# A change to a kernel

A Trainium2 kernel in Tile for eight cores. Each change is traced through the code before it is run; then its result is given, and at the end why.

## The reference

~~~python
import numpy as np
import jax
import jax.numpy as jnp
def _softmax(x, axis=-1):
    return jax.nn.softmax(x, axis=axis)
def _gelu(x):
    return jax.nn.gelu(x, approximate=True)
def _silu(x):
    return jax.nn.silu(x)
def _sigmoid(x):
    return jax.nn.sigmoid(x)
def _layernorm(x, axis=-1, eps=1e-05):
    m = jnp.mean(x, axis=axis, keepdims=True)
    v = jnp.var(x, axis=axis, keepdims=True)
    return (x - m) / jnp.sqrt(v + eps)
def _scatter_add(tgt, idx, src, axis=0):
    return tgt.at[idx].add(src)
def _segment_sum(src, seg, n):
    return jax.ops.segment_sum(src, seg, n)
kernel_name = 'mk_cond_resid_d2_seqx_r4_da0455'
def setup_float32(seed: int=0):
    np.random.seed(seed)
    _w = jnp.asarray
    def _rec_inputs():
        import jax
        import jax.numpy as jnp
        _rk = jax.random.key(0)
        x = -0.000125 + 0.9999 * jax.random.normal(jax.random.fold_in(_rk, 1), (2, 1024, 256), jnp.float32)
        _lenS = 1024 - jax.random.randint(jax.random.fold_in(_rk, 7), (2,), 0, max(1, 1024 // 4) + 1, jnp.int32)
        _lenS2 = 1024 - jax.random.randint(jax.random.fold_in(_rk, 8), (2,), 0, max(1, 1024 // 4) + 1, jnp.int32)
        cond_1024 = -0.00493535 + 1.00056 * jax.random.normal(jax.random.fold_in(_rk, 11), (2, 256), jnp.float32)
        return (x, cond_1024)
    x, cond_1024 = _rec_inputs()
    def _L0_cond_setup():
        import jax, jax.numpy as jnp
        import numpy as np
        import math
        N, T, D, H = (64, 128, 256, 256)
        key = jax.random.key(0)
        k1, k2, k3, k4 = jax.random.split(key, 4)
        x = jax.random.normal(k1, (N, T, D), dtype=jnp.float32)
        h0 = jax.random.normal(k2, (N, H), dtype=jnp.float32)
        Wx = jax.random.normal(k3, (D, 4 * H), dtype=jnp.float32) / math.sqrt(D)
        Wh = jax.random.normal(k4, (H, 4 * H), dtype=jnp.float32) / math.sqrt(H)
        b = jnp.zeros((4 * H,), dtype=jnp.float32)
        return {'x': x, 'h0': h0, 'Wx': Wx, 'Wh': Wh, 'b': b}
    _L0_cond_all = _L0_cond_setup()
    _L0_cond_in = {k: v for k, v in _L0_cond_all.items() if k in ('Wx', 'Wh', 'b')}
    del _L0_cond_all
    def _L1_cond_setup():
        import jax, jax.numpy as jnp
        import numpy as np
        D_MODEL = 256
        D_FF = 1024
        N_EXPERTS = 8
        TOP_K = 2
        N_SHARED = 2
        B, T = (4, 512)
        key = jax.random.key(0)
        ks = jax.random.split(key, 9)
        Hs = D_FF // 2
        Hr = D_FF // 4
        inp = {'x': jax.random.normal(ks[0], (B, T, D_MODEL), dtype=jnp.float32), 't_emb': jax.random.normal(ks[1], (B, D_MODEL), dtype=jnp.float32), 'W_router': 0.01 * jax.random.normal(ks[2], (N_EXPERTS, 2 * D_MODEL), dtype=jnp.float32), 'router_bias': jnp.zeros((N_EXPERTS,), dtype=jnp.float32), 's_w1': 0.02 * jax.random.normal(ks[3], (N_SHARED, Hs, D_MODEL), dtype=jnp.float32), 's_w3': 0.02 * jax.random.normal(ks[4], (N_SHARED, Hs, D_MODEL), dtype=jnp.float32), 's_w2': 0.02 * jax.random.normal(ks[5], (N_SHARED, D_MODEL, Hs), dtype=jnp.float32), 'r_w1': 0.02 * jax.random.normal(ks[6], (N_EXPERTS, Hr, D_MODEL), dtype=jnp.float32), 'r_w2': 0.02 * jax.random.normal(ks[7], (N_EXPERTS, D_MODEL, Hr), dtype=jnp.float32)}
        return inp
    _L1_cond_all = _L1_cond_setup()
    _L1_cond_in = {k: v for k, v in _L1_cond_all.items() if k in ('W_router', 'router_bias', 's_w1', 's_w3', 's_w2', 'r_w1', 'r_w2')}
    del _L1_cond_all
    return {'x': x, 'cond_1024': cond_1024, 'L0_cond_Wx': _L0_cond_in['Wx'], 'L0_cond_Wh': _L0_cond_in['Wh'], 'L0_cond_b': _L0_cond_in['b'], 'L1_cond_W_router': _L1_cond_in['W_router'], 'L1_cond_router_bias': _L1_cond_in['router_bias'], 'L1_cond_s_w1': _L1_cond_in['s_w1'], 'L1_cond_s_w3': _L1_cond_in['s_w3'], 'L1_cond_s_w2': _L1_cond_in['s_w2'], 'L1_cond_r_w1': _L1_cond_in['r_w1'], 'L1_cond_r_w2': _L1_cond_in['r_w2']}
def reference_float32(x, cond_1024, L0_cond_Wx, L0_cond_Wh, L0_cond_b, L1_cond_W_router, L1_cond_router_bias, L1_cond_s_w1, L1_cond_s_w3, L1_cond_s_w2, L1_cond_r_w1, L1_cond_r_w2):
    import jax
    import jax.numpy as jnp
    def _L0_cond_ref(x, h0, Wx, Wh, b):
        import jax, jax.numpy as jnp
        import numpy as np
        import math
        N, T, D, H = (64, 128, 256, 256)
        Hdim = h0.shape[1]
        c0 = jnp.zeros_like(h0)
        xW = jnp.einsum('ntd,dk->tnk', x, Wx) + b
        def step(carry, xw_t):
            prev_h, prev_c = carry
            a = xw_t + prev_h @ Wh
            i = jax.nn.sigmoid(a[:, :Hdim])
            f = jax.nn.sigmoid(a[:, Hdim:2 * Hdim])
            o = jax.nn.sigmoid(a[:, 2 * Hdim:3 * Hdim])
            g = jnp.tanh(a[:, 3 * Hdim:])
            next_c = f * prev_c + i * g
            next_h = o * jnp.tanh(next_c)
            return ((next_h, next_c), next_h)
        _, hs = jax.lax.scan(step, (h0, c0), xW)
        return jnp.transpose(hs, (1, 0, 2))
    def _L1_cond_ref(x, t_emb, W_router, router_bias, s_w1, s_w3, s_w2, r_w1, r_w2):
        import jax, jax.numpy as jnp
        import numpy as np
        D_MODEL = 256
        D_FF = 1024
        N_EXPERTS = 8
        TOP_K = 2
        N_SHARED = 2
        B, T = (4, 512)
        Bn, Tn, C = x.shape
        N = Bn * Tn
        x_flat = x.reshape(N, C)
        t_flat = jnp.broadcast_to(t_emb[:, None, :], (Bn, Tn, C)).reshape(N, C)
        shared_out = jnp.zeros_like(x_flat)
        for e in range(N_SHARED):
            h = jax.nn.silu(x_flat @ s_w1[e].T) * (x_flat @ s_w3[e].T)
            shared_out = shared_out + h @ s_w2[e].T
        shared_out = shared_out / N_SHARED
        router_in = jnp.concatenate([x_flat, t_flat], axis=-1)
        s = jax.nn.sigmoid((router_in @ W_router.T).astype(jnp.float32))
        sel_scores = s + router_bias
        _, topk_idx = jax.lax.top_k(sel_scores, TOP_K)
        s_sel = jnp.take_along_axis(s, topk_idx, axis=1)
        denom = jnp.sum(s_sel, axis=1, keepdims=True)
        gates = jnp.where(denom > 1e-09, s_sel / (denom + 1e-09), 1.0 / TOP_K).astype(x.dtype)
        gates_full = jnp.sum(jax.nn.one_hot(topk_idx, N_EXPERTS, dtype=x.dtype) * gates[..., None], axis=1)
        routed_out = jnp.zeros_like(x_flat)
        for e in range(N_EXPERTS):
            h = jax.nn.gelu(x_flat @ r_w1[e].T, approximate=False)
            routed_out = routed_out + h @ r_w2[e].T * gates_full[:, e:e + 1]
        out = (shared_out + routed_out) / (N_SHARED + TOP_K)
        return out.reshape(Bn, Tn, C)
    x = x + _L0_cond_ref(x, cond_1024, L0_cond_Wx, L0_cond_Wh, L0_cond_b)
    x = x + _L1_cond_ref(x, cond_1024, L1_cond_W_router, L1_cond_router_bias, L1_cond_s_w1, L1_cond_s_w3, L1_cond_s_w2, L1_cond_r_w1, L1_cond_r_w2)
    return x
_drawn_inputs = setup_float32
def setup_float32(seed=0):
    import zlib
    import numpy as np
    out = dict(_drawn_inputs(seed))
    spreads = {'L0_cond_b': (0.0, 0.1), 'L1_cond_router_bias': (0.0, 0.737)}
    factors = {'cond_1024': 8.0,
     'L1_cond_W_router': 8.0,
     'L1_cond_s_w1': 8.0,
     'L1_cond_s_w3': 8.0,
     'L1_cond_s_w2': 8.0,
     'L1_cond_r_w1': 5.933,
     'L1_cond_r_w2': 5.759}
    for name, (base, spread) in spreads.items():
        noise = np.random.default_rng([zlib.crc32(name.encode()), seed]).standard_normal(out[name].shape)
        drawn = base * np.exp(spread * noise) if base else spread * noise
        out[name] = jnp.asarray(drawn.astype(out[name].dtype))
    for name, factor in factors.items():
        out[name] = (out[name] * factor).astype(out[name].dtype)
    return out
def setup_inputs():
    return {k: jnp.asarray(v).astype(jnp.bfloat16) for k, v in setup_float32(0).items()}
def reference(**inputs):
    out = reference_float32(**{k: v.astype(jnp.float32) for k, v in inputs.items()})
    return jax.tree.map(lambda v: v.astype(jnp.bfloat16), out)
~~~

## The kernel

This version passes the check below.

~~~python
import concourse.bass as bass
from concourse import mybir
from concourse.masks import make_identity
AF = mybir.ActivationFunctionType
OP = mybir.AluOpType
F32 = mybir.dt.float32
BF = mybir.dt.bfloat16
K = 6
LOW = 4
W = 20
NBS = (74, 74, 64, 64)
STARTS = (0, 74, 148, 212)
NBLK = 4
NT = 276
NEG = -29952.0
ALL = ("core_a", "core_b", "hbm")
GROUP = [list(range(8))]
def input_shard_spec():
    return {
        "L1_cond_r_w1": (ALL, None, None),
        "L1_cond_r_w2": (ALL, None, None),
        "L1_cond_s_w1": ("core_a", ("core_b", "hbm"), None),
        "L1_cond_s_w3": ("core_a", ("core_b", "hbm"), None),
        "L1_cond_s_w2": ("core_a", None, ("core_b", "hbm")),
    }
def kernel(tc, ins, outs):
    nc = tc.nc
    out = outs[0][:, :, :]
    ins = {k: v[tuple(slice(None) for _ in v.shape)] for k, v in ins.items()}
    x = ins["x"].flatten_outer_dims()
    cond = ins["cond_1024"]
    ET = mybir.EngineType
    spid = nc.sync.partition_id()
    own = nc.s_assert_within(spid * 256, 0, 1792, skip_runtime_bounds_check_because="rank is 0 to 7")
    with (
        tc.sbuf_pool(name="sb", bufs=1) as sb,
        tc.psum_pool(name="ps", bufs=1) as pp,
    ):
        def bank(i, dt=F32):
            return pp.tile([128, 512 if dt == F32 else 1024], dt, name=f"bank{i}", tag=f"p{i}")
        xs = sb.tile([128, 2, 256], BF, name="xs")
        xs2 = sb.tile([W, 256], BF, name="xs2")
        wx = sb.tile([128, 2, 1024], BF, name="wx")
        wh = sb.tile([128, 2, 1024], BF, name="wh")
        cT = sb.tile([128, 2], BF, name="cT")
        wxv = ins["L0_cond_Wx"].rearrange("(k p) m -> p k m", p=128)
        whv = ins["L0_cond_Wh"].rearrange("(k p) m -> p k m", p=128)
        dum = sb.tile([1, 1], F32, name="dum")
        nc.gpsimd.memset(dum[:], 0.0)
        c2 = sb.tile([128, 2, 2], BF, name="c2")
        with tc.manual_schedule(engines={ET.Activation}):
            nc.scalar.dma_start(out=wx[:, :, 0:512], in_=wxv[:, :, 0:512])
            with nc.allow_non_contiguous_dma(reason="512 elements"):
                nc.scalar.dma_start(out=c2[:].rearrange("p b k -> p (b k)"), in_=cond.flatten().rearrange("(j p) -> p j", p=128))
            nc.scalar.activation(out=dum[:], in_=dum[:], func=AF.Sigmoid)
        warm = sb.tile([128, 512], BF, name="warm")
        nc.vector.memset(warm[:], 0.0)
        bw = sb.tile([128, 1024], BF, name="bw")
        nc.vector.memset(bw[:], 0.0)
        nc.vector.memset(bw[32:33, 256:512], NEG)
        nc.vector.memset(bw[64:65, 512:768], NEG)
        nc.scalar.dma_start(out=bw[0:1, :], in_=ins["L0_cond_b"][None, :])
        nc.sync.dma_start(out=xs[:], in_=x[bass.ds(own, 256), :].rearrange("(t p) d -> p t d", p=128))
        off = ((spid % 4 + 3) // 4) * W
        row0 = nc.s_assert_within(spid * 256 - off, 0, 1792, skip_runtime_bounds_check_because="rank is 0 to 7")
        nc.sync.dma_start(out=xs2[:], in_=x[bass.ds(row0, W), :])
        nc.sync.dma_start(out=wx[:, :, 512:1024], in_=wxv[:, :, 512:1024])
        nc.sync.dma_start(out=wh[:], in_=whv)
        vpid = nc.vector.partition_id()
        rw1 = sb.tile([128, 2, 256], BF, name="rw1")
        rw2 = sb.tile([128, 2, 256], BF, name="rw2")
        sw1 = sb.tile([128, 256], BF, name="sw1")
        sw3 = sb.tile([128, 256], BF, name="sw3")
        sw2 = sb.tile([128, 2, 128], BF, name="sw2")
        nc.sync.dma_start(out=rw1[:], in_=ins["L1_cond_r_w1"].rearrange("o (k p) d -> p (o k) d", p=128))
        nc.sync.dma_start(out=rw2[:], in_=ins["L1_cond_r_w2"].rearrange("o (k p) d -> p (o k) d", p=128))
        nc.sync.dma_start(out=sw1[:], in_=ins["L1_cond_s_w1"].flatten_outer_dims())
        nc.sync.dma_start(out=sw3[:], in_=ins["L1_cond_s_w3"].flatten_outer_dims())
        nc.sync.dma_start(out=sw2[:], in_=ins["L1_cond_s_w2"].rearrange("o (k p) h -> p (o k) h", p=128))
        wr = sb.tile([8, 512], BF, name="wr")
        nc.sync.dma_start(out=wr[:], in_=ins["L1_cond_W_router"])
        rb = sb.tile([128, 8], BF, name="rb")
        nc.sync.dma_start(out=rb[:], in_=ins["L1_cond_router_bias"].partition_broadcast(128))
        ident = sb.tile([128, 128], BF, name="ident")
        make_identity(nc, ident[:])
        pw0 = bank(7)
        for _ in range(8):
            nc.tensor.matmul(pw0[:], lhsT=warm[:, 0:128], rhs=warm[:], start=True, stop=True)
        first8 = sb.tile([128, 8], F32, name="first8")
        nc.vector.memset(first8[:], 0.0)
        nc.vector.memset(first8[:, 0:1], 1.0)
        nc.vector.memset(first8[:, 4:5], 1.0)
        rr = [sb.tile([128, 96], BF, name=f"rr{i}") for i in range(2)]
        for i in range(2):
            nc.vector.memset(rr[i][:], 0.0)
            nc.vector.memset(rr[i][0:1, :], 1.0)
        nc.vector.tensor_copy(out=rr[0][32:33, W:W + 1], in_=first8[32:33, bass.ds(vpid, 1)])
        nc.vector.tensor_copy(out=rr[0][64:65, W - 1:W], in_=first8[64:65, bass.ds(vpid, 1)])
        h0T = sb.tile([128, 2], BF, name="h0T")
        order = {ET.PE, ET.Activation, ET.DVE}
        xT = sb.tile([128, 2, NT], BF, name="xT")
        with tc.manual_schedule(engines=order):
            for k in range(2):
                pX = bank(6 + k, BF)
                ks = slice(k * 128, (k + 1) * 128)
                for t in range(2):
                    nc.tensor.transpose(pX[:, W + t * 128:W + (t + 1) * 128], xs[:, t, ks], ident[:])
                nc.tensor.transpose(pX[:, 0:W], xs2[:, ks], ident[:W, :W])
                if k == 0:
                    nc.vector.tensor_copy(out=xT[:, k, :], in_=pX[:, 0:NT])
                else:
                    nc.scalar.copy(out=xT[:, k, :], in_=pX[:, 0:NT])
            nc.vector.tensor_copy(out=cT[:].rearrange("p (o k) -> p o k", o=1), in_=c2[:, bass.ds(vpid // 4, 1), :])
            nc.vector.tensor_scalar(out=h0T[:], in0=cT[:], scalar1=first8[:, bass.ds(vpid, 1)], scalar2=None, op0=OP.mult)
        mine = sb.tile([128, 14 * 128], BF, name="mine")
        every = sb.tile([128, 8, 14 * 128], BF, name="every")
        wrT = sb.tile([128, 4, 8], BF, name="wrT")
        blocks = []
        for k in range(2):
            for j in range(2):
                blocks.append(rw1[:, j, k * 128:(k + 1) * 128])
        for k in range(2):
            for j in range(2):
                blocks.append(rw2[:, j, k * 128:(k + 1) * 128])
        for src in (sw1, sw3):
            for k in range(2):
                blocks.append(src[:, k * 128:(k + 1) * 128])
        for j in range(2):
            blocks.append(sw2[:, j, :])
        def prep(g):
            if g == 4:
                pR = bank(6, BF)
                for k in range(4):
                    nc.tensor.transpose(pR[:, k * 8:(k + 1) * 8], wr[:, k * 128:(k + 1) * 128], ident[:8, :8])
                nc.vector.tensor_copy(out=wrT[:].rearrange("p a b -> p (a b)"), in_=pR[:, 0:32])
                with tc.collective(replica_groups=GROUP, shared_outs=[every[:]], sems=1) as cc:
                    (recv,) = cc.sems
                    inc = cc.remote_dma_broadcast_einops(every[:], mine[:], remote_sem=recv, repeat="R p f -> S p R f")
                    cc.wait_inc(recv, inc, acquire=[every[:]])
                return
            pW = bank(7 - g % 2, BF)
            lo, hi = (0, 4, 8, 11)[g], (4, 8, 11, 14)[g]
            for j in range(lo, hi):
                nc.tensor.transpose(pW[:, (j - lo) * 128:(j - lo + 1) * 128], blocks[j], ident[:])
            nc.vector.tensor_copy(out=mine[:, lo * 128:hi * 128], in_=pW[:, 0:(hi - lo) * 128])
        pb_ = [bank(b) for b in range(6)]
        def chunk(b, m):
            if m < 6:
                return pb_[b], m * NBS[b]
            return pb_[4 + b // 2], (b % 2) * 2 * NBS[0] + (m - 6) * NBS[b]
        def opens(b, m):
            return m == 0 or (m == 6 and b in (0, 2))
        hl = [sb.tile([128, 2, NT], BF, name=f"hl{i}") for i in range(2)]
        hb = [sb.tile([128, 2, NT], F32, name=f"hb{i}") for i in range(2)]
        db = [sb.tile([128, 2, NT + 1], BF, name=f"db{i}") for i in range(2)]
        for d in db:
            nc.vector.memset(d[:, :, 0:1], 0.0)
        tl = {}
        for nm, w, lead in (("gi", 2, 0), ("gg", 2, 0), ("fo", 4, 1), ("uu", 2, 1), ("tch", 2, 0)):
            for b in range(NBLK):
                for dt in (BF, F32):
                    tl[nm, b, dt] = sb.tile([128, w, NBS[b] + lead], dt, name=f"{nm}{b}{'l' if dt == BF else 'f'}")
        cb = [sb.tile([128, 2, NBS[b] + 1], F32, name=f"cb{b}") for b in range(NBLK)]
        for dt in (BF, F32):
            for b in range(NBLK):
                nc.gpsimd.memset(tl["fo", b, dt][:, 0:2, 0:1], 0.0)
            nc.gpsimd.memset(tl["uu", 0, dt][:, :, 0:1], 0.0)
        def hist(it):
            return hl[it % 2] if it <= LOW else hb[it % 2]
        def mms(it, b):
            c0, n = STARTS[b], NBS[b]
            chs = (6, 7, 0, 1, 2, 3, 4, 5) if it > 1 or b else (0, 1, 2, 3, 6, 7, 4, 5)
            for m in chs:
                pt, p0 = chunk(b, m)
                o_ap = pt[:, p0:p0 + n]
                ms = slice(m * 128, (m + 1) * 128)
                if it == 1:
                    for k in range(2):
                        nc.tensor.matmul(o_ap, lhsT=wx[:, k, ms], rhs=xT[:, k, c0:c0 + n], start=(k == 0 and opens(b, m)), stop=False, skip_group_check=True)
                    nc.tensor.matmul(o_ap, lhsT=bw[:, ms], rhs=rr[min(b, 1)][:, 0:n], start=False, stop=False, skip_group_check=True)
                else:
                    d = db[(it - 1) % 2]
                    for k in range(2):
                        nc.tensor.matmul(o_ap, lhsT=wh[:, k, ms], rhs=d[:, k, c0:c0 + n], start=False, stop=(it == K and k == 1), skip_group_check=True)
        def initial_hidden():
            for m in (6, 7, 0, 1, 2, 3, 4, 5):
                pt, p0 = chunk(0, m)
                for k in range(2):
                    nc.tensor.matmul(pt[:, p0 + W:p0 + W + 1], lhsT=wh[:, k, m * 128:(m + 1) * 128], rhs=h0T[:, k:k + 1], start=False, stop=False, skip_group_check=True)
        def gates_act(it, b):
            n = NBS[b]
            dt = BF if it <= LOW else F32
            gi, gg, fo = (tl[nm, b, dt] for nm in ("gi", "gg", "fo"))
            pg, p0 = chunk(b, 6)
            nc.scalar.activation(out=gg[:], in_=pg[:, p0:p0 + 2 * n].rearrange("p (a n) -> p a n", a=2), func=AF.Tanh)
            nc.scalar.activation(out=gi[:], in_=pb_[b][:, 0:2 * n].rearrange("p (a n) -> p a n", a=2), func=AF.Sigmoid)
            nc.scalar.activation(out=fo[:, :, 1:], in_=pb_[b][:, 2 * n:6 * n].rearrange("p (a n) -> p a n", a=4), func=AF.Sigmoid)
        def update(it, b):
            n = NBS[b]
            dt = BF if it <= LOW else F32
            gi, gg, fo, uu = (tl[nm, b, dt] for nm in ("gi", "gg", "fo", "uu"))
            nc.vector.tensor_tensor(out=uu[:, :, 1:], in0=gi[:], in1=gg[:], op=OP.mult)
        def carry(it, b):
            uu = tl["uu", b, BF if it <= LOW else F32]
            if b > 0:
                nc.gpsimd.tensor_copy(out=uu[:, :, 0:1], in_=cb[b - 1][:, :, NBS[b - 1]:NBS[b - 1] + 1])
        def scan(it, b):
            dt = BF if it <= LOW else F32
            fo, uu = tl["fo", b, dt], tl["uu", b, dt]
            nc.vector.tensor_tensor_scan(out=cb[b][:].rearrange("p a n -> p (a n)"), data0=fo[:, 0:2, :].rearrange("p a n -> p (a n)"), data1=uu[:].rearrange("p a n -> p (a n)"), initial=0.0, op0=OP.mult, op1=OP.add)
        x2 = sb.tile([128, 2, 256], BF, name="x2")
        def back_act(it, b):
            nc.scalar.activation(out=tl["tch", b, BF if it <= LOW else F32][:], in_=cb[b][:, :, 1:], func=AF.Tanh)
        def hidden(it, b):
            c0, n = STARTS[b], NBS[b]
            dt = BF if it <= LOW else F32
            fo, tch = tl["fo", b, dt], tl["tch", b, dt]
            h = hist(it)[:, :, c0:c0 + n]
            if it == 1:
                dn = db[it % 2][:, :, c0 + 1:c0 + n + 1]
                nc.vector.tensor_tensor(out=dn, in0=fo[:, 2:4, 1:], in1=tch[:], op=OP.mult)
                nc.gpsimd.tensor_copy(out=h, in_=dn)
            else:
                nc.vector.tensor_tensor(out=h, in0=fo[:, 2:4, 1:], in1=tch[:], op=OP.mult)
        def delta(it, b):
            c0, n = STARTS[b], NBS[b]
            h = hist(it)[:, :, c0:c0 + n]
            if it == 1:
                return
            if it < K:
                (nc.gpsimd if it == K - 1 else nc.vector).tensor_tensor(out=db[it % 2][:, :, c0 + 1:c0 + n + 1], in0=h, in1=hist(it - 1)[:, :, c0:c0 + n], op=OP.subtract)
            else:
                lo = max(c0, W)
                src = (xT[:, :, lo:c0 + n], hist(it)[:, :, lo:c0 + n])
                (nc.vector if b else nc.gpsimd).tensor_tensor(out=x2[:, :, lo - W:c0 + n - W], in0=src[0], in1=src[1], op=OP.add)
        slots = [(it, b) for it in range(1, K + 1) for b in range(NBLK)]
        iota = sb.tile([128, 8], F32, name="iota")
        for e in range(8):
            nc.gpsimd.memset(iota[:, e:e + 1], float(e))
        iota_b = iota[:].rearrange("p (o e) -> p o e", o=1).to_broadcast([128, 2, 8])
        s = sb.tile([128, 2, 8], F32, name="s")
        th = sb.tile([128, 2, 8], F32, name="th")
        gates = sb.tile([128, 2, 8], F32, name="gates")
        hall = sb.tile([128, 2, 8, 128], BF, name="hall")
        fin = [sb.tile([128, 256], BF, name=f"fin{t}") for t in range(2)]
        allf = [sb.tile([128, 8, 256], BF, name=f"allf{t}") for t in range(2)]
        nb = [0]
        def rot():
            b_ = (0, 1, 7, 2, 3, 4)[nb[0] % 6]
            nb[0] += 1
            return bank(b_)
        def first_layer(dst, t, srcs):
            for q, pair in enumerate(srcs):
                for k in range(2):
                    nc.tensor.matmul(dst[:, q * 128:(q + 1) * 128], lhsT=pair[k], rhs=x2[:, k, t * 128:(t + 1) * 128], start=(q == 0 and k == 0), stop=(k == 1), skip_group_check=True)
        def shared(t, g):
            pa, pb = rot(), rot()
            first_layer(pa, t, [[every[:, r, (8 + k) * 128:(9 + k) * 128] for k in range(2)] for r in range(4 * g, 4 * g + 4)])
            first_layer(pb, t, [[every[:, r, (10 + k) * 128:(11 + k) * 128] for k in range(2)] for r in range(4 * g, 4 * g + 4)])
            sl = sb.tile([128, 512], BF, name=f"sl{t}{g}")
            nc.scalar.activation(out=sl[:], in_=pa[:], func=AF.Silu)
            nc.vector.scalar_tensor_tensor(out=hall[:, t, 4 * g:4 * g + 4, :].rearrange("p a n -> p (a n)"), in0=pb[:], scalar=0.125, in1=sl[:], op0=OP.mult, op1=OP.mult)
        hhi = sb.tile([128, 2, 256], BF, name="hhi")
        hlo = sb.tile([128, 2, 256], BF, name="hlo")
        def router_known():
            for t in range(2):
                o_ap = pr[:, t * 8:(t + 1) * 8]
                for k in range(2):
                    nc.tensor.matmul(o_ap, lhsT=cT[:, k:k + 1].to_broadcast([128, 128]), rhs=wrT[:, 2 + k, :], start=(t == 0 and k == 0), stop=False, skip_group_check=True)
                for k in range(2):
                    nc.tensor.matmul(o_ap, lhsT=xT[:, k, W + t * 128:W + (t + 1) * 128], rhs=wrT[:, k, :], start=False, stop=False, skip_group_check=True)
        def split(t):
            ts = slice(W + t * 128, W + (t + 1) * 128)
            d = slice(t * 128, (t + 1) * 128)
            nc.gpsimd.tensor_copy(out=hhi[:, :, d], in_=hist(K)[:, :, ts])
            nc.gpsimd.tensor_tensor(out=hlo[:, :, d], in0=hist(K)[:, :, ts], in1=hhi[:, :, d], op=OP.subtract)
        def router(t):
            o_ap = pr[:, t * 8:(t + 1) * 8]
            for i, src in enumerate((hhi, hlo)):
                for k in range(2):
                    nc.tensor.matmul(o_ap, lhsT=src[:, k, t * 128:(t + 1) * 128], rhs=wrT[:, k, :], start=False, stop=(i == 1 and k == 1), skip_group_check=True)
        def gate():
            nc.scalar.activation(out=th[:].rearrange("p a b -> p (a b)"), in_=pr[:, 0:16], func=AF.Tanh, scale=0.5)
            nc.vector.tensor_scalar(out=s[:], in0=th[:], scalar1=0.5, scalar2=0.5, op0=OP.mult, op1=OP.add)
            sel = sb.tile([128, 2, 8], F32, name="sel")
            nc.vector.tensor_tensor(out=sel[:], in0=s[:], in1=rb[:].rearrange("p (o e) -> p o e", o=1).to_broadcast([128, 2, 8]), op=OP.add)
            mx = sb.tile([128, 2, 8], F32, name="mx")
            ix = sb.tile([128, 2, 8], mybir.dt.uint32, name="ix")
            for t in range(2):
                nc.vector.max(out=mx[:, t, :], in_=sel[:, t, :])
            for t in range(2):
                nc.vector.max_index(out=ix[:, t, :], in_max=mx[:, t, :], in_values=sel[:, t, :])
            ixf = sb.tile([128, 2, 2], F32, name="ixf")
            nc.vector.tensor_copy(out=ixf[:], in_=ix[:, :, 0:2])
            m0 = sb.tile([128, 2, 8], F32, name="m0")
            m1 = sb.tile([128, 2, 8], F32, name="m1")
            g = nc.gpsimd
            nc.vector.tensor_tensor(out=m0[:], in0=iota_b, in1=ixf[:, :, 0:1].to_broadcast([128, 2, 8]), op=OP.is_equal)
            nc.vector.tensor_tensor(out=m1[:], in0=iota_b, in1=ixf[:, :, 1:2].to_broadcast([128, 2, 8]), op=OP.is_equal)
            g.tensor_tensor(out=m0[:], in0=m0[:], in1=m1[:], op=OP.add)
            g.tensor_tensor(out=s[:], in0=s[:], in1=m0[:], op=OP.mult)
            d4 = sb.tile([128, 2, 4], F32, name="d4")
            d2 = sb.tile([128, 2, 2], F32, name="d2")
            den = sb.tile([128, 2, 1], F32, name="den")
            g.tensor_tensor(out=d4[:], in0=s[:, :, 0:4], in1=s[:, :, 4:8], op=OP.add)
            g.tensor_tensor(out=d2[:], in0=d4[:, :, 0:2], in1=d4[:, :, 2:4], op=OP.add)
            g.tensor_tensor(out=den[:], in0=d2[:, :, 0:1], in1=d2[:, :, 1:2], op=OP.add)
            r = sb.tile([128, 2, 1], F32, name="r")
            g.tensor_scalar(out=r[:], in0=den[:], scalar1=1e-9, scalar2=None, op0=OP.add)
            ok = sb.tile([128, 2, 1], F32, name="ok")
            g.tensor_scalar(out=ok[:], in0=den[:], scalar1=1e-9, scalar2=0.25, op0=OP.is_gt, op1=OP.mult)
            half = sb.tile([128, 2, 1], F32, name="half")
            g.tensor_scalar(out=half[:], in0=ok[:], scalar1=-0.5, scalar2=0.125, op0=OP.mult, op1=OP.add)
            g.tensor_tensor(out=m0[:], in0=m0[:], in1=half[:].to_broadcast([128, 2, 8]), op=OP.mult)
            return m0, r, ok
        def gate2(m0, r, ok):
            g = nc.gpsimd
            ri = sb.tile([128, 2, 1], F32, name="ri")
            nc.vector.reciprocal(out=ri[:], in_=r[:])
            g.tensor_tensor(out=r[:], in0=ri[:], in1=ok[:], op=OP.mult)
            g.tensor_tensor(out=s[:], in0=s[:], in1=r[:].to_broadcast([128, 2, 8]), op=OP.mult)
            g.tensor_tensor(out=gates[:], in0=s[:], in1=m0[:], op=OP.add)
        ges = {}
        def routed(t, g):
            ph = rot()
            first_layer(ph, t, [[every[:, e, k * 256 + j * 128:k * 256 + (j + 1) * 128] for k in range(2)] for e in (2 * g, 2 * g + 1) for j in range(2)])
            ge = sb.tile([128, 2, 2, 128], BF, name=f"ge{t}{g}")
            nc.scalar.activation(out=ge[:].rearrange("p e j n -> p (e j n)"), in_=ph[:], func=AF.Gelu)
            ges[t, g] = ge
        def base(t):
            o_ap = po[:, t * 256:(t + 1) * 256]
            for k in range(2):
                nc.tensor.matmul(o_ap[:, k * 128:(k + 1) * 128], lhsT=x2[:, k, t * 128:(t + 1) * 128], rhs=ident[:], start=(t == 0 and k == 0), stop=False, skip_group_check=True)
            for r in range(8):
                nc.tensor.matmul(o_ap, lhsT=hall[:, t, r, :], rhs=every[:, r, 12 * 128:14 * 128], start=False, stop=(r == 7), skip_group_check=True)
            nc.scalar.copy(out=base_sb[t][:], in_=o_ap)
        base_sb = [sb.tile([128, 256], F32, name=f"base{t}") for t in range(2)]
        acc = {}
        def second(t, g):
            py2 = rot()
            for i in range(2):
                e = 2 * g + i
                for j in range(2):
                    nc.tensor.matmul(py2[:, i * 256:(i + 1) * 256], lhsT=ges[t, g][:, i, j, :], rhs=every[:, e, 512 + j * 256:512 + (j + 1) * 256], start=(i == 0 and j == 0), stop=(j == 1), skip_group_check=True)
            for i in range(2):
                e = 2 * g + i
                y, ge = py2[:, i * 256:(i + 1) * 256], gates[:, t, e:e + 1]
                a = acc[t, e] = sb.tile([128, 256], F32, name=f"acc{t}{e}")
                if e in (0, 1, 3):
                    nc.scalar.activation(out=a[:], in_=y, func=AF.Copy, scale=ge)
                    if e:
                        nc.gpsimd.tensor_tensor(out=a[:], in0=a[:], in1=acc[t, {1: 0, 3: 1}[e]][:], op=OP.add)
                    continue
                if e == 6:
                    a5 = sb.tile([128, 256], F32, name=f"acc{t}35")
                    nc.vector.tensor_tensor(out=a5[:], in0=acc[t, 3][:], in1=acc[t, 5][:], op=OP.add)
                    prev = a5
                else:
                    prev = {2: base_sb[t], 4: acc.get((t, 2)), 5: acc.get((t, 4)), 7: acc.get((t, 6))}[e]
                nc.vector.scalar_tensor_tensor(out=fin[t][:] if e == 7 else a[:], in0=y, scalar=ge, in1=prev[:], op0=OP.mult, op1=OP.add)
        outv = out.flatten_outer_dims().rearrange("(r t p) d -> t p r d", t=2, p=128)
        def finish(t):
            with tc.collective(replica_groups=GROUP, shared_outs=[allf[t][:]], sems=1) as cc:
                (recv,) = cc.sems
                inc = cc.remote_dma_broadcast_einops(allf[t][:], fin[t][:], remote_sem=recv, repeat="R p f -> S p R f")
                cc.wait_inc(recv, inc, acquire=[allf[t][:]])
            nc.sync.dma_start(out=outv[t], in_=allf[t][:])
        pd = bank(7)
        pr = bank(6)
        with tc.manual_schedule(engines=order):
            for i, (it, b) in enumerate(slots):
                back = slots[i - 2] if i > 1 else None
                if i == 0:
                    mms(1, 0)
                    mms(1, 1)
                    gates_act(1, 1)
                    initial_hidden()
                    gates_act(1, 0)
                    update(1, 1)
                elif i > 1:
                    mms(it, b)
                    gates_act(it, b)
                if i:
                    back_act(*slots[i - 1])
                if back and back[0] > LOW:
                    update(it, b)
                    carry(it, b)
                    hidden(*back)
                    if i == len(slots) - 1:
                        delta(*back)
                        scan(it, b)
                    else:
                        scan(it, b)
                        delta(*back)
                else:
                    if back:
                        hidden(*back)
                    if i != 1:
                        update(it, b)
                    carry(it, b)
                    if back:
                        delta(*back)
                    scan(it, b)
                if 4 <= i < 8:
                    prep(i - 4)
                if i == 9:
                    prep(4)
                if i == 11:
                    router_known()
                if i == len(slots) - 1:
                    split(0)
            for _ in range(5):
                nc.tensor.matmul(pd[:], lhsT=warm[:, 0:128], rhs=warm[:], start=True, stop=True)
            back_act(*slots[-1])
            for sl_ in slots[-2:]:
                hidden(*sl_)
                delta(*sl_)
            split(1)
            po = bank(5)
            shared(0, 0)
            shared(0, 1)
            router(0)
            router(1)
            shared(1, 0)
            gt = gate()
            shared(1, 1)
            gate2(*gt)
            routed(0, 0)
            routed(0, 1)
            base(0)
            routed(0, 2)
            second(0, 0)
            routed(0, 3)
            second(0, 1)
            routed(1, 0)
            second(0, 2)
            routed(1, 1)
            second(0, 3)
            finish(0)
            base(1)
            routed(1, 2)
            second(1, 0)
            routed(1, 3)
            second(1, 1)
            second(1, 2)
            second(1, 3)
            finish(1)
~~~

## The check

Each version is built for the chip and then run in the instruction-level simulator with its race detector on. The run must end, and the outputs must be finite and agree with the reference within bounds. A version can fail by a data race, a semaphore race, a deadlock, NaN or inf, wrong values, a read of memory that it has not written, or a refusal by the build. The simulator fills memory that was never written with NaN and refuses most reads of bytes that still belong to an earlier tile. Tile gives a tile its slot at its first write; tiles of one tag take their slots in the order in which the code first writes them, while other ready work may be reordered; a deadlock over slots is found when the kernel is built. The race detector takes semaphore waits and drains, with what follows from them, as order. Queue order serves between TensorE's matmuls and transposes, except in the row-tile case below; on another engine it does not order a compute instruction's write after an earlier compute instruction's read, whatever the distance. It also counts as data races, when nothing orders them, two engines on one PSUM bank and 32-partition quadrant, reads included; two matmuls from different row tiles of one tiling mode into one bank and quadrant; and two Pool instructions in which different Q7 cores both read or both write the same 16 partitions, the cores being counted from each operand's start partition. A wait on an engine's compute instruction covers its earlier compute instructions. Most reads of SBUF or PSUM bytes last written under another tensor's name are refused, padding included.

## Change 1, to the kernel above

~~~diff
--- before.py
+++ after.py
@@ -1,3 +1,4 @@
+import numpy as np
 import concourse.bass as bass
 from concourse import mybir
 from concourse.masks import make_identity
@@ -13,6 +14,7 @@
 NBLK = 4
 NT = 276
 NEG = -29952.0
+SETTLED = 0.01
 ALL = ("core_a", "core_b", "hbm")
 GROUP = [list(range(8))]
 def input_shard_spec():
@@ -83,6 +85,8 @@
         nc.sync.dma_start(out=rb[:], in_=ins["L1_cond_router_bias"].partition_broadcast(128))
         ident = sb.tile([128, 128], BF, name="ident")
         make_identity(nc, ident[:])
+        ident32 = sb.tile([128, 128], F32, name="ident32")
+        nc.gpsimd.tensor_copy(out=ident32[:], in_=ident[:])
         pw0 = bank(7)
         for _ in range(8):
             nc.tensor.matmul(pw0[:], lhsT=warm[:, 0:128], rhs=warm[:], start=True, stop=True)
@@ -209,6 +213,7 @@
             fo, uu = tl["fo", b, dt], tl["uu", b, dt]
             nc.vector.tensor_tensor_scan(out=cb[b][:].rearrange("p a n -> p (a n)"), data0=fo[:, 0:2, :].rearrange("p a n -> p (a n)"), data1=uu[:].rearrange("p a n -> p (a n)"), initial=0.0, op0=OP.mult, op1=OP.add)
         x2 = sb.tile([128, 2, 256], BF, name="x2")
+        bk = {}
         def back_act(it, b):
             nc.scalar.activation(out=tl["tch", b, BF if it <= LOW else F32][:], in_=cb[b][:, :, 1:], func=AF.Tanh)
         def hidden(it, b):
@@ -242,8 +247,8 @@
         th = sb.tile([128, 2, 8], F32, name="th")
         gates = sb.tile([128, 2, 8], F32, name="gates")
         hall = sb.tile([128, 2, 8, 128], BF, name="hall")
-        fin = [sb.tile([128, 256], BF, name=f"fin{t}") for t in range(2)]
-        allf = [sb.tile([128, 8, 256], BF, name=f"allf{t}") for t in range(2)]
+        fin = [sb.tile([128, 274 - 18 * t], BF, name=f"fin{t}") for t in range(2)]
+        allf = [sb.tile([128, 8, 274 - 18 * t], BF, name=f"allf{t}") for t in range(2)]
         nb = [0]
         def rot():
             b_ = (0, 1, 7, 2, 3, 4)[nb[0] % 6]
@@ -262,25 +267,25 @@
             nc.vector.scalar_tensor_tensor(out=hall[:, t, 4 * g:4 * g + 4, :].rearrange("p a n -> p (a n)"), in0=pb[:], scalar=0.125, in1=sl[:], op0=OP.mult, op1=OP.mult)
         hhi = sb.tile([128, 2, 256], BF, name="hhi")
         hlo = sb.tile([128, 2, 256], BF, name="hlo")
-        def router_known():
+        def router_known(ct, xcols):
             for t in range(2):
-                o_ap = pr[:, t * 8:(t + 1) * 8]
+                o_ap = bk["r"][:, t * 8:(t + 1) * 8]
                 for k in range(2):
-                    nc.tensor.matmul(o_ap, lhsT=cT[:, k:k + 1].to_broadcast([128, 128]), rhs=wrT[:, 2 + k, :], start=(t == 0 and k == 0), stop=False, skip_group_check=True)
+                    nc.tensor.matmul(o_ap, lhsT=ct[:, k:k + 1].to_broadcast([128, 128]), rhs=wrT[:, 2 + k, :], start=(t == 0 and k == 0), stop=False, skip_group_check=True)
                 for k in range(2):
-                    nc.tensor.matmul(o_ap, lhsT=xT[:, k, W + t * 128:W + (t + 1) * 128], rhs=wrT[:, k, :], start=False, stop=False, skip_group_check=True)
+                    nc.tensor.matmul(o_ap, lhsT=xcols[:, k, t * 128:(t + 1) * 128], rhs=wrT[:, k, :], start=False, stop=False, skip_group_check=True)
         def split(t):
             ts = slice(W + t * 128, W + (t + 1) * 128)
             d = slice(t * 128, (t + 1) * 128)
             nc.gpsimd.tensor_copy(out=hhi[:, :, d], in_=hist(K)[:, :, ts])
             nc.gpsimd.tensor_tensor(out=hlo[:, :, d], in0=hist(K)[:, :, ts], in1=hhi[:, :, d], op=OP.subtract)
         def router(t):
-            o_ap = pr[:, t * 8:(t + 1) * 8]
+            o_ap = bk["r"][:, t * 8:(t + 1) * 8]
             for i, src in enumerate((hhi, hlo)):
                 for k in range(2):
                     nc.tensor.matmul(o_ap, lhsT=src[:, k, t * 128:(t + 1) * 128], rhs=wrT[:, k, :], start=False, stop=(i == 1 and k == 1), skip_group_check=True)
         def gate():
-            nc.scalar.activation(out=th[:].rearrange("p a b -> p (a b)"), in_=pr[:, 0:16], func=AF.Tanh, scale=0.5)
+            nc.scalar.activation(out=th[:].rearrange("p a b -> p (a b)"), in_=bk["r"][:, 0:16], func=AF.Tanh, scale=0.5)
             nc.vector.tensor_scalar(out=s[:], in0=th[:], scalar1=0.5, scalar2=0.5, op0=OP.mult, op1=OP.add)
             sel = sb.tile([128, 2, 8], F32, name="sel")
             nc.vector.tensor_tensor(out=sel[:], in0=s[:], in1=rb[:].rearrange("p (o e) -> p o e", o=1).to_broadcast([128, 2, 8]), op=OP.add)
@@ -328,7 +333,7 @@
             nc.scalar.activation(out=ge[:].rearrange("p e j n -> p (e j n)"), in_=ph[:], func=AF.Gelu)
             ges[t, g] = ge
         def base(t):
-            o_ap = po[:, t * 256:(t + 1) * 256]
+            o_ap = bk["o"][:, t * 256:(t + 1) * 256]
             for k in range(2):
                 nc.tensor.matmul(o_ap[:, k * 128:(k + 1) * 128], lhsT=x2[:, k, t * 128:(t + 1) * 128], rhs=ident[:], start=(t == 0 and k == 0), stop=False, skip_group_check=True)
             for r in range(8):
@@ -357,16 +362,134 @@
                     prev = a5
                 else:
                     prev = {2: base_sb[t], 4: acc.get((t, 2)), 5: acc.get((t, 4)), 7: acc.get((t, 6))}[e]
-                nc.vector.scalar_tensor_tensor(out=fin[t][:] if e == 7 else a[:], in0=y, scalar=ge, in1=prev[:], op0=OP.mult, op1=OP.add)
+                nc.vector.scalar_tensor_tensor(out=fin[t][:, 0:256] if e == 7 else a[:], in0=y, scalar=ge, in1=prev[:], op0=OP.mult, op1=OP.add)
         outv = out.flatten_outer_dims().rearrange("(r t p) d -> t p r d", t=2, p=128)
         def finish(t):
             with tc.collective(replica_groups=GROUP, shared_outs=[allf[t][:]], sems=1) as cc:
                 (recv,) = cc.sems
                 inc = cc.remote_dma_broadcast_einops(allf[t][:], fin[t][:], remote_sem=recv, repeat="R p f -> S p R f")
                 cc.wait_inc(recv, inc, acquire=[allf[t][:]])
-            nc.sync.dma_start(out=outv[t], in_=allf[t][:])
+            nc.sync.dma_start(out=outv[t], in_=allf[t][:, :, 0:256])
+        def moe(mid, end0, end1):
+            shared(0, 0)
+            shared(0, 1)
+            router(0)
+            router(1)
+            shared(1, 0)
+            gt = gate()
+            shared(1, 1)
+            gate2(*gt)
+            mid()
+            routed(0, 0)
+            routed(0, 1)
+            base(0)
+            routed(0, 2)
+            second(0, 0)
+            routed(0, 3)
+            second(0, 1)
+            routed(1, 0)
+            second(0, 2)
+            routed(1, 1)
+            second(0, 3)
+            end0()
+            base(1)
+            routed(1, 2)
+            second(1, 0)
+            routed(1, 3)
+            second(1, 1)
+            second(1, 2)
+            second(1, 3)
+            end1()
+        halo = sb.tile([128, 2, 257], F32, name="halo")
+        carried = fin[0][:, 256:274].bitcast(F32)
+        def change():
+            g = nc.gpsimd
+            g.tensor_tensor(out=halo[:], in0=hist(K)[:, :, W - 1:NT], in1=hist(K - 1)[:, :, W - 1:NT], op=OP.subtract)
+            g.tensor_copy(out=carried[:, 1:3], in_=hist(K)[:, :, W - 1])
+            g.tensor_copy(out=carried[:, 3:5], in_=cb[0][:, :, W])
+            g.tensor_copy(out=carried[:, 5:7], in_=hist(K)[:, :, NT - 1])
+            g.tensor_copy(out=carried[:, 7:9], in_=cb[3][:, :, NBS[3]])
+            nc.vector.tensor_reduce(out=carried[:, 0:1], in_=halo[:], axis=mybir.AxisListType.XY, op=OP.max, apply_absolute_value=True)
+        def unsettled():
+            got = allf[0][:, :, 256:274].bitcast(F32)
+            four = got.rearrange("p (b r) c -> p b r c", b=2)
+            gaps = sb.tile([128, 32], F32, name="gaps")
+            nc.vector.tensor_tensor(out=gaps[:, 0:24].rearrange("p (b r c) -> p b r c", b=2, r=3), in0=four[:, :, 1:4, 1:5], in1=four[:, :, 0:3, 5:9], op=OP.subtract)
+            nc.vector.tensor_copy(out=gaps[:, 24:32], in_=got[:, :, 0])
+            worst = sb.tile([128, 1], F32, name="worst")
+            nc.vector.tensor_reduce(out=worst[:], in_=gaps[:], axis=mybir.AxisListType.X, op=OP.max, apply_absolute_value=True)
+            pt = bank(6)
+            nc.tensor.transpose(pt[0:1, 0:128], worst[:], ident32[:])
+            top = sb.tile([1, 1], F32, name="top")
+            nc.vector.tensor_reduce(out=top[:], in_=pt[0:1, 0:128], axis=mybir.AxisListType.X, op=OP.max)
+            return top
+        def sequential():
+            wh32 = sb.tile([128, 2, 1024], F32, name="wh32")
+            nc.vector.tensor_copy(out=wh32[:], in_=wh[:])
+            xa = sb.tile([128, 2, 2048], BF, name="xa")
+            hs = sb.tile([128, 2, 2048], F32, name="hs")
+            for j in range(16):
+                xf = sb.tile([128, 256], BF, name=f"xf{j % 2}")
+                nc.sync.dma_start(out=xf[:], in_=x[j * 128:(j + 1) * 128, :])
+                pX = bank(6, BF)
+                for k in range(2):
+                    nc.tensor.transpose(pX[:, k * 128:(k + 1) * 128], xf[:, k * 128:(k + 1) * 128], ident[:])
+                nc.vector.tensor_copy(out=xa[:, :, j * 128:(j + 1) * 128], in_=pX[:, 0:256].rearrange("p (k n) -> p k n", k=2))
+            h = sb.tile([128, 2, 2], F32, name="h_now")
+            c = sb.tile([128, 2, 2], F32, name="c_now")
+            nc.vector.tensor_copy(out=h[:].rearrange("p k b -> p b k"), in_=c2[:])
+            nc.vector.memset(c[:], 0.0)
+            xb = sb.tile([128, 2, 2, 8], BF, name="xb")
+            h8 = sb.tile([128, 2, 2, 8], F32, name="h8")
+            sg = sb.tile([128, 6, 2], F32, name="sg")
+            tg = sb.tile([128, 2, 2], F32, name="tg")
+            ug = sb.tile([128, 2, 2], F32, name="ug")
+            xav = xa[:].rearrange("p k (b t) -> p k b t", b=2)
+            hsv = hs[:].rearrange("p k (b t) -> p k b t", b=2)
+            with tc.For_i(0, 128, 1) as iv:
+                for b in range(2):
+                    nc.vector.tensor_copy(out=xb[:, :, b, :], in_=xav[:, :, b, bass.ds(iv * 8, 8)])
+                pa = bank(0)
+                for m in range(8):
+                    ms = slice(m * 128, (m + 1) * 128)
+                    o_ap = pa[:, m * 16:(m + 1) * 16]
+                    for k in range(2):
+                        nc.tensor.matmul(o_ap, lhsT=wx[:, k, ms], rhs=xb[:, k].rearrange("p b t -> p (b t)"), start=(m == 0 and k == 0), stop=False, skip_group_check=True)
+                    nc.tensor.matmul(o_ap, lhsT=bw[0:1, ms], rhs=rr[1][0:1, 0:16], start=False, stop=False, skip_group_check=True)
+                pav = pa[:, 0:128].rearrange("p (m b t) -> p m b t", m=8, b=2)
+                for t in range(8):
+                    for m in range(8):
+                        for k in range(2):
+                            nc.tensor.matmul(pav[:, m, :, t], lhsT=wh32[:, k, m * 128:(m + 1) * 128], rhs=h[:, k, :], start=False, stop=(k == 1), skip_group_check=True)
+                    nc.scalar.activation(out=sg[:], in_=pav[:, 0:6, :, t], func=AF.Sigmoid)
+                    nc.scalar.activation(out=tg[:], in_=pav[:, 6:8, :, t], func=AF.Tanh)
+                    nc.vector.tensor_tensor(out=ug[:], in0=sg[:, 0:2, :], in1=tg[:], op=OP.mult)
+                    nc.vector.tensor_tensor(out=c[:], in0=c[:], in1=sg[:, 2:4, :], op=OP.mult)
+                    nc.vector.tensor_tensor(out=c[:], in0=c[:], in1=ug[:], op=OP.add)
+                    nc.scalar.activation(out=tg[:], in_=c[:], func=AF.Tanh)
+                    nc.vector.tensor_tensor(out=h[:], in0=sg[:, 4:6, :], in1=tg[:], op=OP.mult)
+                    nc.vector.tensor_copy(out=h8[:, :, :, t], in_=h[:])
+                for b in range(2):
+                    nc.vector.tensor_copy(out=hsv[:, :, b, bass.ds(iv * 8, 8)], in_=h8[:, :, b, :])
+            rows = out.flatten_outer_dims()
+            ct = sb.tile([128, 2], BF, name="ct")
+            xc = sb.tile([128, 2, 256], BF, name="xc")
+            hc = sb.tile([128, 2, 256], F32, name="hc")
+            with tc.For_i(0, 8, 1) as jv:
+                nc.vector.tensor_copy(out=xc[:], in_=xa[:, :, bass.ds(jv * 256, 256)])
+                nc.vector.tensor_copy(out=hc[:], in_=hs[:, :, bass.ds(jv * 256, 256)])
+                nc.vector.tensor_copy(out=ct[:].rearrange("p (o k) -> p o k", o=1), in_=c2[:, bass.ds(jv // 4, 1), :])
+                nc.vector.tensor_tensor(out=x2[:], in0=xc[:], in1=hc[:], op=OP.add)
+                nc.vector.tensor_copy(out=hhi[:], in_=hc[:])
+                nc.vector.tensor_tensor(out=hlo[:], in0=hc[:], in1=hhi[:], op=OP.subtract)
+                bk["r"] = bank(6)
+                bk["o"] = bank(5)
+                router_known(ct, xc)
+                def store(t):
+                    nc.sync.dma_start(out=rows[bass.ds(jv * 256 + t * 128, 128), :], in_=fin[t][:, 0:256])
+                moe(lambda: None, lambda: store(0), lambda: store(1))
         pd = bank(7)
-        pr = bank(6)
+        bk["r"] = bank(6)
         with tc.manual_schedule(engines=order):
             for i, (it, b) in enumerate(slots):
                 back = slots[i - 2] if i > 1 else None
@@ -406,7 +529,7 @@
                 if i == 9:
                     prep(4)
                 if i == 11:
-                    router_known()
+                    router_known(cT, xT[:, :, W:NT])
                 if i == len(slots) - 1:
                     split(0)
             for _ in range(5):
@@ -416,32 +539,9 @@
                 hidden(*sl_)
                 delta(*sl_)
             split(1)
-            po = bank(5)
-            shared(0, 0)
-            shared(0, 1)
-            router(0)
-            router(1)
-            shared(1, 0)
-            gt = gate()
-            shared(1, 1)
-            gate2(*gt)
-            routed(0, 0)
-            routed(0, 1)
-            base(0)
-            routed(0, 2)
-            second(0, 0)
-            routed(0, 3)
-            second(0, 1)
-            routed(1, 0)
-            second(0, 2)
-            routed(1, 1)
-            second(0, 3)
-            finish(0)
-            base(1)
-            routed(1, 2)
-            second(1, 0)
-            routed(1, 3)
-            second(1, 1)
-            second(1, 2)
-            second(1, 3)
-            finish(1)
+            bk["o"] = bank(5)
+            moe(change, lambda: finish(0), lambda: finish(1))
+            top = unsettled()
+        bad = nc.values_load(top[:].bitcast(mybir.dt.int32), min_val=0, max_val=2**31 - 1, skip_runtime_bounds_check_because="any bit pattern of a maximum of absolute values")
+        with tc.If(bad > int(np.float32(SETTLED).view(np.int32))):
+            sequential()
~~~

### Trace

1. The diff, hunk by hunk.
- `import numpy as np` and `SETTLED = 0.01`: constants only.
- `ident32` [128,128] F32, 512 B, copied on Pool from `ident`.
- `bk = {}` replaces `pr` (tag p6) and `po` (tag p5).
- `fin[0]` and `allf[0]` grow to 274 columns; `fin[1]` and `allf[1]` stay at 256.
- `router_known(ct, xcols)`, `router`, `gate` and `base` take banks from `bk`.
- `second` writes `fin[t][:, 0:256]`, and `finish` stores `allf[t][:, :, 0:256]`.
- `moe` wraps the old tail, with `mid`, `end0` and `end1` as hooks.
- `change` adds `halo` and the F32 view `carried`. `unsettled` adds `gaps`, `worst`, `top` and a bank 6 tile.
- `sequential` adds `wh32`, `xa`, `hs`, `xf0/1`, small state tiles, banks 6, 0 and 5, and two `For_i` loops.
- The end adds `values_load` and `tc.If`.

2. Order of the old tail. The removed calls run shared(0,0), shared(0,1), router(0), router(1), shared(1,0), gate, shared(1,1), gate2, routed(0,0) and on to second(1,3), finish(1). `moe` repeats them in that order, with `mid()` after `gate2` and the finishes as hooks. No wait disappears. `rot` is called 8 times in `shared`, 8 in `routed` and 8 in `second`: 24, and 24 % 6 = 0, so a later pass starts again at bank 0.

3. Does `router_known(cT, xT[:, :, W:NT])` read other columns? t=0 gives 20 to 148 and t=1 gives 148 to 276 of `xT`, as the old `W + t*128` did. The two forms are identical.

4. Is `carried` aligned and fully written? Column 256 of BF is byte 512, and 18 BF are 36 B, that is 9 F32. Writes: 0:1 by the reduce, 1:3, 3:5, 5:7 and 7:9 by Pool copies. All nine are covered, and 0:256 comes from e == 7, so the collective reads no unwritten byte. The slot is taken by the first write, through the same tile `fin[0]`. In `allf[0]` a rank row is 548 B, 137 F32, and the view starts at 548r + 512, a multiple of 4. The Trainium skill's SBUF page asks for a start at a multiple of the element size, which holds.

5. Do the broadcast bytes matter as BF? The F32 bits of hidden and cell values travel under a BF type. The low half of a random mantissa has all eight BF exponent bits set about once in 256, so some pairs look like BF NaN. The DMA keeps the same type on both sides and moves bytes. The engine readers are the F32 view in `unsettled` and nothing else; the output store takes 0:256 only. Whether the simulator tests DMA payloads for finiteness is not printed. This stays a residual risk, not a demonstrated fault.

6. Right columns in `change`? K = 6: hist(6) = hb[0], hist(5) = hb[1], both F32. `halo` takes W-1 to NT: 19 to 276 = 257 columns, matching its shape. `cb` stores time t at t+1, so time 19 is `cb[0][:, :, 20]`, index W; the last time of block 3 is index 64 = NBS[3]. `hb[0]` and `cb` get no later write after `hidden` and `scan`. Both are written before `mid()`. The Pool copies start at partition 0 on every operand, so each Q7 core keeps its own partitions. The DVE reduce waits for `halo` from Pool, which depends on nothing later in the DVE order, so no cycle forms.

7. `unsettled` shapes. `four` is [128, 2, 4, 9]. In0 is ranks 1:4, fields 1:5 (h and c at W-1); in1 is ranks 0:3, fields 5:9 (h and c at the end). The count is 2*3*4 = 24, equal to `gaps[:, 0:24]`, and 24:32 takes eight change values. Each operand has three free dims, and the Vector `tensor_tensor` layout takes 3-D patterns beside the channel count. All 32 columns are written before the reduce. `allf[0]` is acquired by `cc.wait_inc` in `finish(0)`, ahead of these reads in the code.

8. The transpose: `worst` is [128,1] stationary, `ident32` [128,128] moving, output [1,128] F32 in bank 6. All three dtypes are F32. The earlier bank 6 tile, `bk["r"]`, was last read by the `gate` activation, so the slot frees. `ident32` was written at the start. The final reduce reads exactly [0:1, 0:128]. `top` has one element, nonnegative, so its int32 bits order like its value; 0.01 becomes a positive int32.

9. Could the threshold trip? Iteration 6 adds `wh` times h5-h4, after five contractions from the first iterate, with bf16 rounding of h4 near 0.002 to 0.004. Twenty warm-up steps with forget gates near one half leave little of the start. Rank 0 and 4 columns before W are excluded from the gap ranks, and their column 19 has its output gate forced shut by NEG on row 64, so its change is zero. A value under 0.01 looks likely. All cores hold the same `allf[0]` data and take the same branch, and `sequential` has no collective, so neither branch can strand a core.

10. If the branch runs or merely builds: `wh32` 8192 + `xa` 8192 + `hs` 16384 + `xf` 1024 + `xc` 1024 + `hc` 2048 + `halo` 2056 B and small tiles is about 40 KB on roughly 130 KB, under about 208 KiB. First loop, iv = 0: columns 0:8; iv = 64: 512:520; iv = 127: 1016:1024 of each batch. The m=0, k=0 matmul clears bank 0's bits; other columns overwrite on their first write. The 128 columns are all written before step t adds `wh32` times `h`. F32 is paired with F32. Act's read of step t precedes the next `h`, on which the next matmuls depend, so PE and Act do not meet in the bank.

11. Second loop: jv = 0, 4, 7 give columns 0, 1024, 1792 and c2 rows 0, 1, 1. Row stores jv*256 + t*128 end at 2048. Tiles repeated by name (`sl00`, `ge00`, `acc00`) reuse one slot after their readers. The tags follow a code order that is itself runnable, so first writes in that order need no later tile. Stores to `out` follow the `finish` stores through Tile's tracking.

12. Is h0 right in the fallback? c2 is [p, b, k], h is [p, k, b], and the copy rearranges h to "p b k". The values match, and c starts at zero.

13. Weighing. No certain fault appears. The riskiest new access is the F32 tail broadcast under BF; full coverage by the five writes to `carried` and the 4-byte row pitch close the written-bytes and alignment questions. What remains is builder acceptance of the strided bitcasts, the 31-bit `values_load` and loops inside `If`, a finiteness test on the BF payload, and the length of a taken branch. The forecast is a pass.

Verdict before the run: it passes the check (chance of passing: 68 in 100).

### Result

The version produced NaN or inf.

~~~text
concourse.bass_interp.WorkerFailure: Worker process crashed during simulation: 2 (exit code 1), 4 (exit code 1), 5 (exit code 1)
Worker 2 raised bass_rust.NonfiniteError: fin0_273 has 6 nan elements, 0.017107664233576642%
(The other workers' errors are in this exception's `raised`, and on stderr.)
~~~

## Trying a fix

Step 5 names it. `fin0_273` holds 128 × 274 = 35072 BF elements; 6 of them are 0.0171%, on worker 2, whose `carried` halves spell BF NaN. The repair must send true BF numbers: high and low parts of nine values fill the same 18 columns.

~~~diff
--- before.py
+++ after.py
@@ -402,5 +402,5 @@
             end1()
         halo = sb.tile([128, 2, 257], F32, name="halo")
-        carried = fin[0][:, 256:274].bitcast(F32)
+        carried = sb.tile([128, 9], F32, name="carried")
         def change():
             g = nc.gpsimd
@@ -411,7 +411,10 @@
             g.tensor_copy(out=carried[:, 7:9], in_=cb[3][:, :, NBS[3]])
             nc.vector.tensor_reduce(out=carried[:, 0:1], in_=halo[:], axis=mybir.AxisListType.XY, op=OP.max, apply_absolute_value=True)
+            g.tensor_copy(out=fin[0][:, 256:265], in_=carried[:])
+            g.tensor_tensor(out=fin[0][:, 265:274], in0=carried[:], in1=fin[0][:, 256:265], op=OP.subtract)
         def unsettled():
-            got = allf[0][:, :, 256:274].bitcast(F32)
-            four = got.rearrange("p (b r) c -> p b r c", b=2)
+            got = sb.tile([128, 8, 9], F32, name="got")
+            nc.vector.tensor_tensor(out=got[:], in0=allf[0][:, :, 256:265], in1=allf[0][:, :, 265:274], op=OP.add)
+            four = got[:].rearrange("p (b r) c -> p b r c", b=2)
             gaps = sb.tile([128, 32], F32, name="gaps")
             nc.vector.tensor_tensor(out=gaps[:, 0:24].rearrange("p (b r c) -> p b r c", b=2, r=3), in0=four[:, :, 1:4, 1:5], in1=four[:, :, 0:3, 5:9], op=OP.subtract)
~~~

Every BF element sent is now the rounding of a finite value or of its remainder, so none can be NaN. The two parts keep about 16 significant bits, ample against 0.01. Both tail writes cover 256:274, and Tile orders the Pool reads after the reduce. The new tiles take 36 and 288 bytes per partition. What remains is what the NaN may have hidden: `values_load`, the `If` arm, and a long `sequential` if the threshold trips. Chance of passing: 72 in 100.

The patched version passed the check.

The pass confirms that, with the tail sent as BF high and low parts, the check finds no non-finite value; it was not run on a chip. The patch cures the fault that the check reports, since the elements sent are now real BF numbers; it mends no result that a chip would have got wrong. The try's "must" is too strong: it shows one repair, and sending the nine values from a tile declared float32 was not tried. It gives up the exact float32 values, keeping about 16 significant bits, and adds two Pool instructions and one Vector add. `fin[1]` has no such tail. The pass does not show whether `sequential` ran.

## Why change 1 failed

The deciding rule is that, with few exceptions, the elements that an instruction or a DMA reads through a view of a float type have to be finite numbers in that view's type, also in an intermediate tile that is only moved. It comes from the check, which lists "NaN or inf" among the failures, and from the message, which names an intermediate tile. Before the change `fin[0]` had 256 columns, all written as BF results by `second`, so no foreign bits could be read as BF.

On a chip only the checker objects: source and destination share a type, and the Trainium skill's DMA page calls such a transfer a plain memcpy, with a cast only where the dtypes differ.

The trace in hindsight. Step 5 reached the place and left it. It called the matter "a residual risk, not a demonstrated fault" because a finiteness test on DMA payloads was "not printed". The check lists "NaN or inf" as a failure without limiting it to the outputs, so an intermediate such as `fin[0]` had to be counted as exposed.

The missing step was a count: 128 partitions × 9 values is 1152 low halves per core, which with random low halves means about 4.5 NaN patterns on average on each of eight cores; worker 2 had 6. That makes the event almost certain on data with full mantissas, as most values of `hist(K)` and `cb` have; the halo difference of two close values can end in zero bits, and it is only one of the nine fields. Step 5 saw that the DMA has the same type on both sides and moves bytes, but did not count it as an access under BF, although `finish(0)` reads all of `fin[0][:]` under that type.

Step 13 named the right access and still listed "a finiteness test on the BF payload" as open, yet forecast a pass. The coverage and the 4-byte pitch that it leaned on answer unwritten bytes and alignment but not bit patterns. The recounts in steps 2, 4, 6 and 10 hold. The patched version passed, but its result does not say whether the `If` branch was taken.

To carry over. When a change packs float32 bits into a bfloat16 tile through `bitcast`, count the low halves that decode as NaN and find every access that reads the tile under its declared float type. Under this check such bits should not travel as BF; sending each value as a BF high part and a BF remainder passed, where the lost bits do not matter.
